# A change to a kernel

A Trainium2 kernel in raw Bass. Each change is traced through the code before it is run; then its result is given, and at the end why.

## The inputs

From the reference program:

~~~python
kernel_name = 'mk_flamingo_gated_d2_seqx_r8_6d8ba3'
~~~

The reference program's inputs, by name, type and shape:

~~~text
x: float32 [16, 128, 128]
ctx_1024: float32 [16, 77, 128]
g_xattn: float32 [2]
g_ffn: float32 [2]
L0_xattn_Wq: float32 [128, 128]
L0_xattn_bq: float32 [128]
L0_xattn_Wk: float32 [128, 128]
L0_xattn_bk: float32 [128]
L0_xattn_Wv: float32 [128, 128]
L0_xattn_bv: float32 [128]
L0_xattn_Wo: float32 [128, 128]
L0_xattn_bo: float32 [128]
L0_ffn_norm1_w: float32 [128]
L0_ffn_norm2_w: float32 [128]
L0_ffn_wq: float32 [128, 128]
L0_ffn_wk: float32 [128, 128]
L0_ffn_wv: float32 [128, 128]
L0_ffn_wo: float32 [128, 128]
L0_ffn_router_w: float32 [128, 8]
L0_ffn_sh_gate: float32 [128, 256]
L0_ffn_sh_up: float32 [128, 256]
L0_ffn_sh_down: float32 [256, 128]
L0_ffn_e_gate: float32 [8, 128, 256]
L0_ffn_e_up: float32 [8, 128, 256]
L0_ffn_e_down: float32 [8, 256, 128]
L1_xattn_w_sim: float32 [384]
L1_xattn_b_sim: float32 [1]
L1_xattn_W_qv: float32 [512, 128]
L1_xattn_b_qv: float32 [128]
L1_ffn_Wg: float32 [16, 128]
L1_ffn_We_gate: float32 [16, 64, 128]
L1_ffn_We_up: float32 [16, 64, 128]
L1_ffn_We_down: float32 [16, 128, 64]
L1_ffn_Ws_gate: float32 [256, 128]
L1_ffn_Ws_up: float32 [256, 128]
L1_ffn_Ws_down: float32 [128, 256]
L1_ffn_Wsg: float32 [1, 128]
~~~

## The kernel

This version passes the check below. Parts that the changes do not touch are left out, as marked.

~~~python
from contextlib import ExitStack
import concourse.bass as bass
from concourse import mybir
F32 = mybir.dt.float32
BF16 = mybir.dt.bfloat16
F32R = mybir.dt.float32r
I32 = mybir.dt.int32
U32 = mybir.dt.uint32
ALU = mybir.AluOpType
ACT = mybir.ActivationFunctionType
AX = mybir.AxisListType
P = 128
B = 16
D = 128
H = 16
# ... lines 16 to 19 left out
G = 4
GB = B // G
GT = GB * P
SCALE = float(DH) ** -0.5
LN_EPS = 1e-5
RMS_EPS = 1e-6
RSQRT_SEED = float(0x5F3759DF)
SLOT = 64
# ... lines 28 to 30 left out
NQS, NKS, NKT, NVZ = 4, 3, 3, 4
# ... lines 32 to 36 left out
HALVE = 2
SELECT_AT = (3, 6, 9)
def build(nc, a, out):
# ... lines 40 to 47 left out
    with ExitStack() as ctx:
# ... lines 49 to 52 left out
        PS = ctx.enter_context(nc.psum_tensor("PS", [P, 8, 512], F32))
# ... lines 54 to 57 left out
        stats = sb("stats", [P, B, 6])
        mean, var, rstd, nmr, r2 = (sb(n, [P, B]) for n in ("mean", "var", "rstd", "nmr", "r2"))
        t_a, t_b, t_c = (sb(n, [P, B]) for n in ("t_a", "t_b", "t_c"))
# ... lines 61 to 84 left out
        grstd, gnmr = sb("grstd", [P, 2 * GB]), sb("gnmr", [P, 2 * GB])
        LG = sb("LG", [P, B, E1 + 1])
        PR = sb("PR", [P, B, E0 + 1])
# ... lines 88 to 93 stand in the diff
        comb = sb("comb", [P, B, E1 + 1])
        combt = sb("combt", [P, B, E1 + 1])
        CS = sb("CS", [P, B, P], BF16)
# ... lines 97 to 100 left out
        BB = sb("BB", [P, P])
        bm, bs = sb("bm", [GB, 1]), sb("bs", [GB, 2])
# ... lines 103 to 106 left out
        less_half = sb("less_half", [P, 1])
        p_a, p_b, p_c, p_d = (sb(n, [P, B]) for n in ("p_a", "p_b", "p_c", "p_d"))
        with ExitStack() as early:
# ... lines 110 to 116 left out
            KS = [sbe(f"KS{u}", [P, H, SLOT], BF16) for u in range(2)]
            mxA = [sbe(f"mxA{u}", [P, GB, H]) for u in range(2)]
            tgbo = sbe("tgbo", [P, D])
            KS.append(sbe("KS2", [P, H, SLOT], BF16))
# ... lines 121 to 126 left out
            HALF = B // 2
            var2, rs2 = (sbe(n, [P, 2, 2, HALF]) for n in ("var2", "rs2"))
# ... lines 129 to 161 left out
        def stage(name, **by):
            made = {}
            for eng, names in by.items():
                for n in names.split():
                    made[n] = sem(f"{name}_{n}")
# ... lines 167 to 173 left out
        halved = sem("halved")
        turn_ps, turn_hi, turn_lo = sem("turn_ps"), sem("turn_hi"), sem("turn_lo")
        consts, pool_c, dve_c = sem("consts"), sem("pool_c"), sem("dve_c")
# ... lines 177 to 183 stand in the diff
                 for m in range(2)]
        r_chain = [sem(f"r{m}_chain") for m in range(2)]
        m_sem = stage("m", pe="bc g u down yn", act="silu hi yt", dve="scaled hid yx x st", pool="lo")
        c_sem = stage("c", pe="t s bt at bbt hq hc o", act="xt exp bexp at_sb hq_sb",
                      dve="xn e3 mx a bb bc hcr xh wb xu x mv", pool="cg xb sc")
# ... lines 189 to 211 left out
        def routed(p):
            return slice(0, GB) if p == 0 else slice(GB, B)
# ... lines 214 to 222 left out
        def batches(slot_of, first, last):
            for s in range(first, last):
                slot_of(lambda k: s + k if 0 <= s + k < B else None)
        def row(ap, n):
            return ap.rearrange("(a n) -> a n", a=1).broadcast_to([n, ap.shape[0]])
# ... lines 228 to 230 left out
        def _(sp):
            def tokens(g):
                sp.dma_start(X[:, g * GB:(g + 1) * GB, :], a["x"][g * GB:(g + 1) * GB].rearrange("b s d -> s b d")).then_inc(x_in[g], 16)
            def context(k):
                at = slice(k * B // 2, (k + 1) * B // 2)
# ... lines 236 to 290 left out
        def _(pool):
            for s in at_one["pool"]:
                pool.sem_inc(s, 1)
            n = [0]
            def step(ins):
                n[0] += 1
                ins.then_inc(pool_c, 1)
                pool.wait_ge(pool_c, n[0])
            step(pool.memset(identf[:], 0.0))
            step(pool.affine_select(out=identf[:], in_=identf[:], compare_op=ALU.not_equal, fill=1.0, base=0,
                                    pattern=[[-1, P]], channel_multiplier=1))
            step(pool.memset(hmask[:], 1.0))
            step(pool.affine_select(out=hmask[:], in_=hmask[:], compare_op=ALU.is_ge, fill=0.0, base=0,
                                    pattern=[[-DH, H]], channel_multiplier=1))
            pool.affine_select(out=hmask[:], in_=hmask[:], compare_op=ALU.is_ge, fill=0.0, base=DH - 1,
                               pattern=[[DH, H]], channel_multiplier=-1).then_inc(consts, 1)
            step(pool.tensor_copy(identb[:], identf[:]))
            for v in range(NVZ):
                pool.memset(VZ[v][:], 0.0)
            step(pool.memset(ones[:], 0.0))
            for j in range(HB):
                pool.memset(ones[:, j, DH * j:DH * j + DH], 1.0)
            for u in range(NQS):
                step(pool.memset(QS[u][:].bitcast(F32), 0.0))
            pool.memset(less_half[:], -0.5)
            for k, value in enumerate((LN_EPS, 1.5, -1.0)):
                pool.memset(few[:, k:k + 1], value)
            def moments(at, n):
                st = stats[:, at, :]
                pool.tensor_tensor(p_a[:, 0:n], st[:, :, 1], st[:, :, 4], ALU.add)
                pool.tensor_tensor(p_b[:, 0:n], st[:, :, 1], st[:, :, 4], ALU.subtract)
                step(pool.tensor_tensor(p_c[:, 0:n], st[:, :, 2], st[:, :, 5], ALU.add))
                pool.tensor_scalar(mean[:, at], p_a[:, 0:n], -0.5, None, ALU.mult)
                pool.tensor_scalar(p_c[:, 0:n], p_c[:, 0:n], 1.0 / D, None, ALU.mult)
                step(pool.tensor_tensor(p_b[:, 0:n], p_b[:, 0:n], p_b[:, 0:n], ALU.mult))
                step(pool.tensor_scalar(p_b[:, 0:n], p_b[:, 0:n], 0.25, None, ALU.mult))
                step(pool.tensor_tensor(var[:, at], p_b[:, 0:n], p_c[:, 0:n], ALU.add))
            def inverse_root(y, v, t):
                step(pool.tensor_tensor(y, v, less_half[:].broadcast_to([P, v.shape[1]]), ALU.pow))
                step(pool.tensor_tensor(t, y, y, ALU.mult))
                step(pool.tensor_tensor(t, t, v, ALU.mult))
                step(pool.tensor_scalar(t, t, -0.5, 1.5, ALU.mult, ALU.add))
                step(pool.tensor_tensor(y, y, t, ALU.mult))
            def first_scales(lo, hi):
                at, n = slice(lo * GB, hi * GB), (hi - lo) * GB
                pool.wait_ge(dve_c, hi)
                moments(at, n)
# ... lines 338 to 353 stand in the diff
                if g >= 2:
                    pool.wait_ge(a_sem["t"], g - 1)
                for j in range(GB):
                    b = g * GB + j
                    ins = pool.tensor_scalar(XGA[g % 2][:, j, :], X[:, b, :], rstd[:, b:b + 1], nmr[:, b:b + 1], ALU.mult, ALU.add)
                ins.then_inc(a_sem["xn"], 1)
            def bias_group(g):
                pool.wait_ge(a_sem["xn"], g + 1)
                Xg = X[:, g * GB:(g + 1) * GB, :]
                pool.tensor_tensor(Xg, Xg, tgbo[:].unsqueeze(1).broadcast_to([P, GB, D]), ALU.add).then_inc(a_sem["bias"], 1)
# ... lines 364 to 369 stand in the diff
            pool.wait_ge(bo_in, 16)
            step(pool.tensor_scalar(tgbo[:], bo_r[:], tg[:, 0:1], None, ALU.mult))
            bias_group(0)
            bias_group(1)
# ... lines 374 to 385 stand in the diff
                pool.memset(sel0[:].bitcast(F32), 0.0)
                step(pool.memset(sel1[:].bitcast(F32), 0.0))
                step(pool.tensor_copy(iota_e[:], iota_i[:]))
            def selectors(p):
                step(pool.affine_select(out=sel0[:], in_=sel0[:], compare_op=ALU.not_equal, fill=1.0,
                                        base=-PIECE * p, pattern=[[-1, E0], [0, P]], channel_multiplier=1))
                step(pool.affine_select(out=sel1[:, 0:NC1, :].rearrange("p c (a f) -> p c a f", a=2),
# ... lines 393 to 398 left out
                if p == 2:
                    ins.then_inc(consts, 1)
                else:
                    step(ins)
            n0 = NC0 + 2
            pieces = [(k, c) for k in range(3) for c in range(0, n0, HALVE)]
# ... lines 405 to 410 stand in the diff
                pool.wait_ge(b_sem["hk"], b + 1)
                step(pool.tensor_tensor(k, k, S[:, :, 16:24], ALU.subtract))
                step(pool.tensor_copy(S[:].rearrange("p h (c d) -> p h c d", c=2)[:, :, :, 8:16], k.unsqueeze(2).broadcast_to([P, H, 2, DH])))
                pool.tensor_tensor(S[:, :, 0:8], k, S[:, :, 8:16], ALU.subtract).then_inc(b_sem["split_k"], 1)
            def split_queries(b):
                q, S = T32[b % 2][:, 0, :].rearrange("p (h d) -> p h d", h=H), QS[b % NQS]
                pool.wait_ge(b_sem["hq"], b + 1)
                step(pool.tensor_tensor(q, q, S[:, :, 0:8], ALU.subtract))
                pool.memset(S[:, :, 48:50], 0.0)
                step(pool.tensor_copy(S[:, :, 32:48].rearrange("p h (c d) -> p h c d", c=2), q.unsqueeze(2).broadcast_to([P, H, 2, DH])))
                pool.tensor_tensor(S[:, :, 24:32], q, S[:, :, 32:40], ALU.subtract).then_inc(b_sem["split_q"], 1)
            def halves_of_weights(b):
                if b == 1:
# ... lines 424 to 430 stand in the diff
                    step(pool.tensor_copy(W0H[k][:, at, :], raw[k % 2][:, at, :]))
                    ins = pool.tensor_tensor(W0L[k][:, at, :], raw[k % 2][:, at, :], W0H[k][:, at, :].bitcast(F32), ALU.subtract)
                    if c + HALVE == n0:
                        ins.then_inc(halved, 1)
            def slot(of):
                if of(1) is not None:
                    split_keys(of(1))
                if of(3) is not None:
                    normalised(of(3))
                if of(1) is not None:
# ... lines 441 to 450 stand in the diff
                pool.wait_ge(b_sem["zs"], lo + n)
                pool.tensor_tensor(a_, st[:, :, 1], st[:, :, 1], ALU.mult)
                pool.tensor_tensor(b_, st[:, :, 4], st[:, :, 4], ALU.mult)
                step(pool.tensor_tensor(c_, st[:, :, 2], st[:, :, 5], ALU.add))
                pool.tensor_scalar(c_, c_, 1.0 / D, RMS_EPS, ALU.mult, ALU.add)
                step(pool.tensor_tensor(a_, a_, b_, ALU.add))
                step(pool.tensor_scalar(a_, a_, 0.5, None, ALU.mult))
                step(pool.tensor_tensor(a_, a_, c_, ALU.add))
                inverse_root(rstd[:, at], a_, b_)
                pool.sem_inc(r_sem[0]["scale"], 1)
# ... lines 461 to 482 left out
            def matching(g):
                y, v, h, t, less_mean = grstd[:], p_a[:, 0:2 * GB], p_b[:, 0:2 * GB], p_c[:, 0:2 * GB], p_d[:, 0:2 * GB]
# ... lines 485 to 487 left out
                def wide(c):
                    return c.broadcast_to([P, 2 * GB])
                def root(i=g):
                    pool.wait_ge(c_sem["mv"], i + 2)
                    pool.tensor_tensor(less_mean, gmoments[:, :, 0], wide(few[:, 2:3]), ALU.mult)
                    chained(i, 1, pool.tensor_tensor(v, gmoments[:, :, 1], wide(few[:, 0:1]), ALU.add))
                    pool.tensor_tensor(h, v, wide(less_half[:]), ALU.mult)
                    chained(i, 2, pool.tensor_tensor(y, v, wide(less_half[:]), ALU.pow))
                def better_root(i=g):
# ... lines 497 to 500 left out
                    pool.tensor_tensor(gnmr[:], less_mean, y, ALU.mult).then_inc(c_sem["sc"], 1)
# ... lines 502 to 504 left out
                def bias(j):
                    pool.wait_ge(c_sem["xn"], g + 2)
                    Xg = X[:, bass.ds(g * GB + j, 2), :]
                    pool.tensor_tensor(Xg, Xg, tgb[:].unsqueeze(1).broadcast_to([P, 2, D]), ALU.add).then_inc(c_sem["xb"], 1)
                of_end = ((21, lambda: root(G)), (21, lambda: better_root(G))) if is_last(g) else ()
                return by_chunk((2, lambda: context(0)), (4, lambda: context(2)), (5, root), (6, better_root), (8, lambda: bias(0)),
                                (10, lambda: bias(2)), *of_end, (23 if is_last(g) else 27, lambda: low_tokens(1, g)))
# ... lines 512 to 514 left out
        def _(act):
            for i, n in enumerate(("Wk", "Wv", "Wo", "Wq")):
                act.dma_start(w_nat[:, i, :], a["L0_xattn_" + n]).then_inc(wa_in, 16)
            for n, dst in (("bk", bk_c), ("bv", bv_c), ("bq", bq_c)):
# ... lines 519 to 522 left out
            for s in at_one["act"]:
                act.sem_inc(s, 1)
# ... lines 525 to 536 left out
            def folded_values(g):
                act.wait_ge(a_sem["v2"], g + 1)
                act.activation(V2[g], PS[:, 0, 0:2 * D].rearrange("p (k d) -> p k d", k=2), ACT.Copy).then_inc(a_sem["v2_sb"], 1)
            def turned_group(g):
                act.wait_ge(a_sem["t"], g + 1)
                if g >= 2:
                    act.wait_ge(a_sem["s"], g - 1)
                act.activation(XGTA[g % 2][:], PS[:, 7, :], ACT.Copy).then_inc(a_sem["xt"], 1)
# ... lines 545 to 553 left out
            turned_group(0)
# ... lines 555 to 558 left out
            turned_group(1)
            folded_keys(2)
            folded_values(2)
            turned_probabilities(0)
            exp_group(1)
            turned_group(2)
            folded_keys(3)
# ... lines 566 to 572 stand in the diff
                    act.wait_ge(b_sem["den"], 4 * (b - 1) + j + 1)
                act.activation(EX[j][:], PS[:, 2 + j % 2, :], ACT.Exp, scale=SCALE).then_inc(b_sem["exp"], 1)
            def turned_input(b):
                act.wait_ge(b_sem["t"], b + 1)
                if b >= 2:
                    act.wait_ge(b_sem["qkv"], b - 1)
                act.activation(XNT[b % 2][:], PS[:, 4, 3 * D:4 * D], ACT.Copy, scale=n1w[:]).then_inc(b_sem["xt"], 1)
            def turned_queries(b):
                act.wait_ge(b_sem["q_t"], b + 1)
                if b >= 2:
                    act.wait_ge(b_sem["s"], 4 * (b - 2) + 4)
                act.activation(QT[b % 2][:].rearrange("p c s -> p (c s)"), PS[:, 5, :].bitcast(BF16), ACT.Copy).then_inc(b_sem["q_sb"], 1)
            def turned_queries_less_maximum(b):
                act.wait_ge(b_sem["qm_t"], b + 1)
                if b >= 2:
                    act.wait_ge(b_sem["st"], 4 * (b - 2) + 4)
                act.activation(QM[b % 2][:].rearrange("p c s -> p (c s)"), PS[:, 6, :].bitcast(BF16), ACT.Copy).then_inc(b_sem["qm_sb"], 1)
            def high(dst, b, i, signal):
                act.wait_ge(b_sem["t32"], b + 1)
                act.activation(dst.rearrange("p h (c d) -> p h c d", c=3),
                               T32[b % 2][:, i, :].rearrange("p (h d) -> p h d", h=H).unsqueeze(2).broadcast_to([P, H, 3, DH]),
                               ACT.Copy).then_inc(signal, 1)
            def high_queries(b):
                if b >= NQS:
                    act.wait_ge(b_sem["qm_t"], b - NQS + 1)
                high(QS[b % NQS][:, :, 0:24], b, 0, b_sem["hq"])
            def high_keys(b):
                if b >= NKS:
                    act.wait_ge(b_sem["k_t"], b - NKS + 1)
                high(KS[b % NKS][:, :, 16:40], b, 1, b_sem["hk"])
# ... lines 603 to 626 left out
            def slot(of):
# ... lines 628 to 634 left out
                if of(4) is not None:
                    turned_input(of(4))
                if of(2) is not None:
                    turned_queries(of(2))
# ... lines 639 to 641 left out
                if of(3) is not None:
                    high_queries(of(3))
                if of(1) is not None:
                    turned_queries_less_maximum(of(1))
                if of(4) is not None:
                    high_keys(of(4))
# ... lines 648 to 658 stand in the diff
                base = g * n + OFF[m][0]
                start = isinstance(g, int) and m == 0 and g == 0
                def leading(k):
# ... lines 662 to 690 left out
            def matching(g):
                def xt():
                    act.wait_ge(c_sem["t"], g + 2)
                    act.wait_ge(c_sem["o"], g + 1)
                    act.activation(XGT[:], PS[:, 7, :], ACT.Copy).then_inc(c_sem["xt"], 1)
                def exps():
                    act.wait_ge(c_sem["mx"], g + 2)
                    for j in range(GB):
                        act.activation(AM[:, j, :], PS[:, 7, j * TC:(j + 1) * TC], ACT.Exp, bias=nmx[:, j:j + 1],
                                       accum_out=suma[:, j:j + 1]).then_inc(c_sem["exp"], 1)
                def bexp():
                    act.wait_ge(c_sem["bt"], g * 2 + 3)
                    act.activation(BB[0:GB, :], PS[0:GB, 5, 0:P], ACT.Exp, bias=bm[:], accum_out=bs[:, 0:1]).then_inc(c_sem["bexp"], 1)
                def at_sb():
                    act.wait_ge(c_sem["at"], g + 2)
# ... lines 706 to 716 left out
                return by_chunk((9, xt), (13, exps), (13, bexp), (16, at_sb), (17, hq_sb), (r[0], lambda: turned_tokens(1, g)),
# ... lines 718 to 728 left out
        def _(dve):
# ... lines 730 to 743 left out
            lnc = Chain(ln_chain, 0)
            def some(t, lo, n):
                return t[:, lo:lo + n]
            def rsqrt(dst, src, eps, chain=lnc, lo=0, n=B):
                ta, tb = some(t_a, lo, n), some(t_b, lo, n)
                chain(dve.tensor_scalar(ta, src, eps, None, ALU.add))
                chain(dve.tensor_scalar(dst.bitcast(I32), ta.bitcast(I32), -0.5, RSQRT_SEED, ALU.mult, ALU.add))
                for _ in range(3):
# ... lines 752 to 754 left out
            def moments(st=stats, chain=lnc, lo=0, n=B):
                ta, tb, tc, mn, vr = (some(t, lo, n) for t in (t_a, t_b, t_c, mean, var))
                st = st[:, lo:lo + n, :]
                chain(dve.tensor_tensor(ta, st[:, :, 1], st[:, :, 4], ALU.add))
                chain(dve.tensor_scalar(mn, ta, 0.5, None, ALU.mult))
                chain(dve.tensor_tensor(tb, st[:, :, 1], st[:, :, 4], ALU.subtract))
                chain(dve.scalar_tensor_tensor(out=tc, in0=tb, scalar=0.25, in1=tb, op0=ALU.mult, op1=ALU.mult))
                chain(dve.tensor_tensor(ta, st[:, :, 2], st[:, :, 5], ALU.add))
                chain(dve.scalar_tensor_tensor(out=vr, in0=ta, scalar=1.0 / D, in1=tc, op0=ALU.mult, op1=ALU.add))
            def scales(rs=rstd, nm=nmr, chain=lnc, lo=0, n=B):
                rs, nm = some(rs, lo, n), some(nm, lo, n)
                rsqrt(rs, some(var, lo, n), LN_EPS, chain, lo, n)
                chain(dve.scalar_tensor_tensor(out=nm, in0=some(mean, lo, n), scalar=-1.0, in1=rs, op0=ALU.mult, op1=ALU.mult))
            for s in at_one["dve"]:
                dve.sem_inc(s, 1)
            def first_stats(lo, hi):
                for g in range(lo, hi):
                    dve.wait_ge(x_in[g], 16)
                    for j in range(GB):
                        ins = dve.bn_stats(stats[:, g * GB + j, :], X[:, g * GB + j, :])
                    ins.then_inc(dve_c, 1)
            def first_scales(lo, hi):
                dve.wait_ge(dve_c, hi)
                moments(lo=lo * GB, n=(hi - lo) * GB)
                scales(lo=lo * GB, n=(hi - lo) * GB)
                dve.sem_inc(a_sem["ln"], 1)
            def masked_keys_values(g):
                if g == 0:
                    dve.wait_ge(bias_in, 16 * 3)
                    dve.wait_ge(consts, 1)
# ... lines 785 to 788 left out
                mask = hmask[:].unsqueeze(1).broadcast_to([P, GB * L, H])
                for to, off, bias in ((KA4[g % 2], 0, bk_c), (VA4[g % 2], GB * NK, bv_c)):
                    ins = dve.scalar_tensor_tensor(
                        out=to.rearrange("p b (l h) -> p (b l) h", h=H),
                        in0=PS[:, 5 + g % 2, off:off + GB * NK].rearrange("p (a h) -> p a h", h=H),
                        scalar=bias[:], in1=mask, op0=ALU.add, op1=ALU.mult)
                ins.then_inc(a_sem["kv_sb"], 1)
            def less_row_maximum(g):
                dve.wait_ge(a_sem["s"], g + 1)
                if g >= 2:
                    dve.wait_ge(a_sem["pt"], g - 1)
                S4 = PS[:, 2, 0:GB * NK]
                dve.tensor_reduce(mxA[g % 2][:], S4.rearrange("p (b l h) -> p b h l", b=GB, h=H), AX.X, ALU.max).then_inc(a_sem["mx"], 1)
                dve.wait_ge(a_sem["mx"], g + 1)
                dve.tensor_tensor(PA[g % 2], S4.rearrange("p (b l h) -> p b l h", b=GB, h=H),
                                  mxA[g % 2][:].unsqueeze(2).broadcast_to([P, GB, L, H]), ALU.subtract).then_inc(a_sem["d"], 1)
            def probabilities(g):
                dve.wait_ge(a_sem["e"], g + 1)
                dve.tensor_reduce(mxA[g % 2][:], PA[g % 2].rearrange("p b l h -> p b h l"), AX.X, ALU.add).then_inc(a_sem["sum"], 1)
                dve.wait_ge(a_sem["sum"], g + 1)
                dve.reciprocal(mxA[g % 2][:], mxA[g % 2][:]).then_inc(a_sem["den"], 1)
                dve.wait_ge(a_sem["den"], g + 1)
                dve.tensor_tensor(PA[g % 2], PA[g % 2], mxA[g % 2][:].unsqueeze(2).broadcast_to([P, GB, L, H]), ALU.mult).then_inc(a_sem["p"], 1)
            def attended(g):
                dve.wait_ge(a_sem["y"], g + 1)
                dve.wait_ge(a_sem["bias"], g + 1)
                Xg = X[:, g * GB:(g + 1) * GB, :]
                dve.scalar_tensor_tensor(out=Xg, in0=PS[:, 1, :].rearrange("p (b d) -> p b d", b=GB),
                                         scalar=tg[:, 0:1], in1=Xg, op0=ALU.mult, op1=ALU.add).then_inc(a_sem["x"], 1)
                dve.wait_ge(a_sem["x"], g + 1)
# ... lines 819 to 824 stand in the diff
            masked_keys_values(0)
            masked_keys_values(1)
            less_row_maximum(0)
            masked_keys_values(2)
            probabilities(0)
            less_row_maximum(1)
            masked_keys_values(3)
            dve.wait_ge(tg_ready, 1)
            attended(0)
# ... lines 834 to 843 stand in the diff
                dve.tensor_reduce(by_group[:, 4 * (j // 2):4 * (j // 2) + 4, j % 2], PS[:, j % 2, :].rearrange("p (h t) -> p h t", h=4),
                                  AX.X, ALU.max, negate=True).then_inc(b_sem["max"], 1)
            def maximum_in_pieces(b):
# ... lines 847 to 852 left out
            def queries_and_keys(b):
                dve.wait_ge(b_sem["qkv"], b + 1)
                if b >= 2:
                    dve.wait_ge(b_sem["split_k"], b - 1)
                    dve.wait_ge(b_sem["split_q"], b - 1)
                dve.tensor_scalar(T32[b % 2][:], PS[:, 4, 0:2 * D].rearrange("p (a d) -> p a d", a=2), r2[:, b:b + 1], None,
                                  ALU.mult).then_inc(b_sem["t32"], 1)
            def values_apart(b):
                dve.wait_ge(b_sem["qkv"], b + 1)
                if b >= NVZ:
                    dve.wait_ge(b_sem["den"], 4 * (b - NVZ) + 4)
                blocks = VZ[b % NVZ][:].rearrange("p (c x) -> p c x", c=HB)[:, :, 0:P]
                dve.tensor_scalar(blocks.rearrange("p c (j y) -> p c j y", j=HB)[:, :, :, 0:DH],
                                  PS[:, 4, 2 * D:3 * D].rearrange("p (c j d) -> p c j d", c=HB, j=HB), r2[:, b:b + 1], None,
                                  ALU.mult).then_inc(b_sem["v"], 1)
            def turned_keys(b):
                dve.wait_ge(b_sem["k_t"], b + 1)
                if b >= NKT:
                    dve.wait_ge(b_sem["st"], 4 * (b - NKT) + 4)
                dve.tensor_copy(KT[b % NKT][:].rearrange("p c s -> p (c s)"), PS[:, 6, :].bitcast(BF16)).then_inc(b_sem["k_sb"], 1)
            def context(b):
                dve.wait_ge(b_sem["den"], 4 * b + 4)
# ... lines 875 to 882 left out
            def token_stats(b):
                dve.wait_ge(b_sem["z"], b + 1)
                dve.bn_stats(stats[:, b, :], Z[:, b, :]).then_inc(b_sem["zs"], 1)
            R0 = r_sem[0]
            ROOT = rstd[:, 0:GB]
            def mean_squares():
                ta, tb, st = t_a[:, 0:GB], t_b[:, 0:GB], stats[:, 0:GB, :]
                dve.wait_ge(b_sem["zs"], GB)
                dve.tensor_tensor(tb, st[:, :, 1], st[:, :, 1], ALU.mult)
                lnc(dve.tensor_tensor(ta, st[:, :, 2], st[:, :, 5], ALU.add))
                lnc(dve.tensor_scalar(ta, ta, 1.0 / D, RMS_EPS, ALU.mult, ALU.add))
                lnc(dve.scalar_tensor_tensor(out=ta, in0=tb, scalar=0.5, in1=ta, op0=ALU.mult, op1=ALU.add))
            def first_root():
                ta, tb, st = t_a[:, 0:GB], t_b[:, 0:GB], stats[:, 0:GB, :]
                lnc(dve.scalar_tensor_tensor(out=tb, in0=st[:, :, 4], scalar=0.5, in1=st[:, :, 4], op0=ALU.mult, op1=ALU.mult))
                lnc(dve.tensor_tensor(ta, ta, tb, ALU.add))
                lnc(dve.tensor_scalar(ROOT.bitcast(I32), ta.bitcast(I32), -0.5, RSQRT_SEED, ALU.mult, ALU.add))
            def better_root():
                ta, tb = t_a[:, 0:GB], t_b[:, 0:GB]
                lnc(dve.scalar_tensor_tensor(out=tb, in0=ROOT, scalar=-0.5, in1=ROOT, op0=ALU.mult, op1=ALU.mult))
                lnc(dve.tensor_tensor(tb, tb, ta, ALU.mult))
                lnc(dve.scalar_tensor_tensor(out=ROOT, in0=tb, scalar=1.5, in1=ROOT, op0=ALU.add, op1=ALU.mult))
# ... lines 905 to 927 left out
            def places(p):
# ... lines 929 to 935 left out
                dve.wait_ge(consts, 3)
                io = iota_e[:, 0:E0].unsqueeze(1).broadcast_to([P, nb, E0])
                for k, to in ((0, comb), (1, combt)):
                    C0(dve.tensor_tensor(to[:, at, 0:E0], io, topf[:, at, k:k + 1].broadcast_to([P, nb, E0]), ALU.is_equal))
            def difference_of_two(p):
                at = routed(p)
                e, t = PR[:, at, :], t_b[:, at]
# ... lines 943 to 949 left out
            def weights_in_place(p):
# ... lines 951 to 956 left out
                C0(dve.tensor_tensor(cm, cm, wsel[:, at, 0:1].broadcast_to([P, nb, E0]), ALU.mult))
                C0(dve.tensor_tensor(ct, ct, wsel[:, at, 1:2].broadcast_to([P, nb, E0]), ALU.mult))
                C0(dve.tensor_tensor(cm, cm, ct, ALU.add))
            def weights_in_pieces(p):
                at = routed(p)
                cm = comb[:, at, 0:E0]
                high, middle, low = (CS[:, at, k * PIECE:k * PIECE + E0] for k in range(3))
# ... lines 964 to 969 left out
            def slot(of):
# ... lines 971 to 992 left out
                if of(6) is not None:
                    queries_and_keys(of(6))
# ... lines 995 to 1002 left out
                if of(3) == B - 1:
                    logits_of_group(0)
                    less_largest(0)
# ... lines 1006 to 1020 stand in the diff
            def logits_of(m, C, nb):
                EW = (E0, E1 + 1)[m]
                C(dve.tensor_copy(LG[:, 0:nb, 0:EW], PS[:, RB[m][0], 0:nb * EW].rearrange("p (b e) -> p b e", b=nb)))
# ... lines 1024 to 1027 left out
            def two_largest(m, C, nb):
# ... lines 1029 to 1032 left out
                C(dve.tensor_copy(topf[:, 0:nb, :], topi[:, 0:nb, 0:2]))
            def places_of_two(m, C, nb):
                E = (E0, E1)[m]
                dve.wait_ge(consts, 3)
                io = iota_e[:, 0:E].unsqueeze(1).broadcast_to([P, nb, E])
                for k, to in ((0, comb), (1, combt)):
                    C(dve.tensor_tensor(to[:, 0:nb, 0:E], io, topf[:, 0:nb, k:k + 1].broadcast_to([P, nb, E]), ALU.is_equal))
            def weighted_places(m, C, nb):
                E = (E0, E1)[m]
                cm, ct = comb[:, 0:nb, 0:E], combt[:, 0:nb, 0:E]
                for k, to in ((0, cm), (1, ct)):
                    C(dve.tensor_tensor(to, to, wsel[:, 0:nb, k:k + 1].broadcast_to([P, nb, E]), ALU.mult))
# ... lines 1045 to 1054 left out
            def in_pieces(m, g, C, nb):
# ... lines 1056 to 1059 left out
                for p in range(3):
                    piece = CS[:, 0:nb, p * PIECE:p * PIECE + EW]
# ... lines 1062 to 1092 left out
            def residual(m, g):
# ... lines 1094 to 1102 left out
                if of_first:
# ... lines 1104 to 1107 left out
                    ins.then_inc(S["st"], 1)
# ... lines 1109 to 1117 left out
            def matching(g):
# ... lines 1119 to 1123 left out
                def norm(i=g):
                    dve.wait_ge(S["st"], 1 + (min(i + 1, G) if isinstance(i, int) else i + 1))
# ... lines 1126 to 1129 left out
                    ins.then_inc(c_sem["mv"], 1)
                def xn():
                    dve.wait_ge(c_sem["hc"], g + 1)
                    dve.wait_ge(c_sem["sc"], g + 2)
                    norm_group(XG, 0, c_sem["xn"])
                def e3():
                    dve.wait_ge(c_sem["xt"], g + 2)
# ... lines 1137 to 1139 left out
                def mx():
# ... lines 1141 to 1144 left out
                    dve.scalar_tensor_tensor(out=bt[:], in0=PS[:, 7, GB * TC:GB * TC + GB], scalar=bsim_c[:], in1=nmx[:],
                                             op0=ALU.add, op1=ALU.subtract).then_inc(c_sem["mx"], 1)
                def bmax():
                    dve.wait_ge(c_sem["bt"], g * 2 + 2)
                    dve.tensor_reduce(bm[:], PS[0:GB, 5, 0:P], AX.X, ALU.max, negate=True).then_inc(c_sem["bt"], 1)
                def soft():
                    dve.wait_ge(c_sem["exp"], g * GB + GB + 1)
                    CC(dve.reciprocal(rca[:], suma[:]))
                    dve.tensor_tensor(AM, AM, rca[:].unsqueeze(2).broadcast_to([P, GB, TC]), ALU.mult).then_inc(c_sem["a"], 1)
                    dve.wait_ge(c_sem["bexp"], g + 2)
                    CC(dve.reciprocal(bs[:, 1:2], bs[:, 0:1]))
                    dve.tensor_scalar(BB[0:GB, :], BB[0:GB, :], bs[:, 1:2], None, ALU.mult).then_inc(c_sem["bb"], 1)
# ... lines 1157 to 1182 left out
                def hn():
                    dve.wait_ge(c_sem["sc"], g + 3)
# ... lines 1185 to 1208 left out
        def _(pe):
            for s in at_one["pe"]:
                pe.sem_inc(s, 1)
            pe.wait_ge(consts, 1)
# ... lines 1213 to 1221 left out
            def keep_going(n, to):
                for _ in range(n):
                    pe.transpose(to, identf[:], identf[:])
            def keys_values(g):
                pe.wait_ge(pre_sb, g + 2)
                if g >= 2:
                    pe.wait_ge(a_sem["kv_sb"], g - 1)
# ... lines 1229 to 1231 left out
            def fold_keys(g):
                pe.wait_ge(a_sem["kv_sb"], g + 1)
                if g >= 1:
                    pe.wait_ge(a_sem["v2_sb"], g)
# ... lines 1236 to 1242 left out
            def turn_group(g):
                pe.wait_ge(a_sem["xn"], g + 1)
                if g >= 1:
                    pe.wait_ge(a_sem["xt"], g)
                for j in range(GB):
                    ins = pe.transpose(PS[:, 7, j * P:(j + 1) * P], XGA[g % 2][:, j, :], identf[:])
                ins.then_inc(a_sem["t"], 1)
            def strided_scores(g):
                if g == 0:
                    pe.wait_ge(a_sem["bq"], 1)
                    pe.wait_ge(pre_sb, 5)
                else:
                    pe.wait_ge(a_sem["d"], g)
                pe.wait_ge(a_sem["kq_sb"], g + 1)
                pe.wait_ge(a_sem["xt"], g + 1)
                pe.matmul(PS[:, 2, 0:GB * NK], BQ[:], KA4[g % 2], start=True, stop=False)
                for j in range(GB):
                    ins = pe.matmul(PS[:, 2, j * NK:(j + 1) * NK], XGTA[g % 2][:, j * P:(j + 1) * P], KQ[g][:, j, :],
                                    start=False, stop=(j == GB - 1))
                ins.then_inc(a_sem["s"], 1)
            def turn_probabilities(g):
                pe.wait_ge(a_sem["p"], g + 1)
                if g >= 1:
                    pe.wait_ge(a_sem["pt_sb"], g)
                for k in range(2):
                    ins = pe.transpose(PS[:, 3, k * P:(k + 1) * P], PA[g % 2][:, 2 * k:2 * k + 2, :, :].rearrange("p b l h -> p (b l h)"),
                                       identf[:])
                ins.then_inc(a_sem["pt"], 1)
            def attend(g):
                pe.wait_ge(a_sem["pt_sb"], g + 1)
                pe.wait_ge(a_sem["v2_sb"], g + 1)
                if g >= 1:
                    pe.wait_ge(a_sem["x"], g)
                for u in range(2):
                    r = slice(NK * u, NK * (u + 1))
                    if u == 1:
                        pe.wait_ge(a_sem["y_half"], g + 1)
                    for k in range(2):
                        ins = pe.matmul(PS[:, 1, (2 * k + u) * D:(2 * k + u + 1) * D], PAT[g % 2][r, k * P:(k + 1) * P], V2[g][r, k, :],
                                        start=True, stop=True)
                    ins.then_inc(a_sem["y_half"] if u == 0 else a_sem["y"], 1)
# ... lines 1284 to 1287 left out
            turn_group(0)
            strided_scores(0)
# ... lines 1290 to 1292 left out
            turn_group(1)
            strided_scores(1)
# ... lines 1295 to 1297 left out
            turn_probabilities(0)
            attend(0)
            turn_group(2)
            fold_keys(3)
            fold_values(3)
# ... lines 1303 to 1313 stand in the diff
                if b == 0 and j == 0:
                    pe.wait_ge(a_sem["v2_sb"], G)
                if b == 0 and j == 1:
# ... lines 1317 to 1322 left out
                of_head = slice(SLOT * (j % 2), SLOT * (j % 2) + SLOT)
# ... lines 1324 to 1327 left out
            def scores_t(b, j):
# ... lines 1329 to 1336 left out
                of_head = slice(SLOT * (j % 2), SLOT * (j % 2) + SLOT)
# ... lines 1338 to 1340 left out
                ins.then_inc(b_sem["st"], 1)
            def values(b, j):
                pe.wait_ge(b_sem["exp"], 4 * b + j + 1)
                if j == 0:
                    pe.wait_ge(b_sem["v"], b + 1)
                    pe.wait_ge(a_sem["xt"], G)
# ... lines 1347 to 1351 left out
            def denominators(b, j):
# ... lines 1353 to 1355 left out
                ins.then_inc(b_sem["den"], 1)
# ... lines 1357 to 1361 left out
            def turn_keys(b):
                pe.wait_ge(b_sem["split_k"], b + 1)
                if b >= 1:
                    pe.wait_ge(b_sem["k_sb"], b)
                if b >= 2:
                    pe.wait_ge(b_sem["qm_sb"], b - 1)
                turn(KS[b % NKS], 6, b_sem["k_t"])
            def turn_queries(b):
                pe.wait_ge(b_sem["split_q"], b + 1)
                if b >= 1:
                    pe.wait_ge(b_sem["q_sb"], b)
                turn(QS[b % NQS], 5, b_sem["q_t"])
# ... lines 1374 to 1379 left out
            def turn_input(b):
                pe.wait_ge(b_sem["xn"], b + 1)
                if b >= 1:
                    pe.wait_ge(b_sem["v"], b)
                    pe.wait_ge(b_sem["t32"], b)
                pe.transpose(PS[:, 4, 3 * D:4 * D], Z[:, b, :], identf[:]).then_inc(b_sem["t"], 1)
            def project(b):
                pe.wait_ge(b_sem["xt"], b + 1)
                pe.matmul(PS[:, 4, 0:3 * D], XNT[b % 2][:], wqkv[:], start=True, stop=True).then_inc(b_sem["qkv"], 1)
# ... lines 1389 to 1408 left out
            def turn_weights(k, bank, lo, n):
# ... lines 1410 to 1412 left out
                for j in range(n):
                    ins = pe.transpose(PS[:, bank, :].bitcast(BF16)[:, j * P:(j + 1) * P], CS[:, lo + j, :], identb[:])
                ins.then_inc(r_sem[0]["ct"], 1)
            def slot(of):
# ... lines 1417 to 1424 left out
                if of(5) is not None:
                    project(of(5))
# ... lines 1427 to 1449 left out
                if of(4) is not None:
                    turn_keys(of(4))
                if of(6) is not None:
                    turn_input(of(6))
                if of(4) is not None:
                    turn_queries(of(4))
# ... lines 1456 to 1468 stand in the diff
            pe.wait_ge(r_sem[0]["low"], 2)
            pe.wait_ge(halved, 3)
            S = m_sem
# ... lines 1472 to 1494 left out
            def chunks(m, g, inserts):
# ... lines 1496 to 1507 left out
                for c in range(n):
# ... lines 1509 to 1514 left out
                    if start and c == 0:
                        turn_weights(0, 4, 0, GB)
                        pe.wait_ge(consts, 3)
# ... lines 1518 to 1549 left out
            def matching(g):
                def t():
                    pe.wait_ge(c_sem["xn"], g + 2)
# ... lines 1553 to 1555 left out
                def sims():
                    pe.wait_ge(c_sem["e3"], g + 2)
                    pe.wait_ge(c_sem["xt"], g + 2)
# ... lines 1559 to 1562 left out
                def bts():
                    pe.wait_ge(c_sem["mx"], g + 2)
# ... lines 1565 to 1571 left out
                    ins.then_inc(c_sem["at"], 1)
                def bbts():
                    pe.wait_ge(c_sem["bb"], g + 2)
                    pe.wait_ge(r_sem[1]["ct_sb"], g + 1)
                    pe.transpose(PS[:, 5, P:2 * P], BB[:], identf[:]).then_inc(c_sem["bbt"], 1)
# ... lines 1577 to 1636 left out
~~~

## The check

Each version is built for the chip and then run in the instruction-level simulator with its race detector on. The run must end, and the outputs must be finite and agree with the reference within bounds. A version can fail by a data race, a semaphore race, a deadlock, NaN or inf, wrong values, a read of memory that it has not written, or a refusal by the build. The simulator fills memory that was never written with NaN and refuses most reads of bytes that still belong to an earlier tile.

## Change 1, to the kernel above

~~~diff
--- before.py
+++ after.py
@@ -88,6 +88,7 @@
         top = sb("top", [P, B, 8])
         topi = sb("topi", [P, B, 8], U32)
         topf = sb("topf", [P, B, 2])
+        amoments = topf
         iota_i = sb("iota_i", [P, E1], I32)
         iota_e = sb("iota_e", [P, E1])
         wsel = sb("wsel", [P, B, 2])
@@ -177,7 +178,7 @@
         tg_ready, pre_ps, pre_sb = sem("tg_ready"), sem("pre_ps"), sem("pre_sb")
         out_done = sem("out_done")
         a_sem = {n: sem(f"a_{n}") for n in ("t", "kv", "kq", "v2", "s", "pt", "y", "y_half", "xt", "kq_sb", "v2_sb", "e", "pt_sb",
-                                            "ln", "kv_sb", "mx", "d", "sum", "den", "p", "x", "st", "xn", "bq", "bias")}
+                                            "ln", "kv_sb", "mx", "d", "sum", "den", "p", "x", "st", "mv", "sc", "xn", "bq", "bias")}
         b_sem = {n: sem(f"b_{n}") for n in ("t", "qkv", "k_t", "q_t", "s", "qm_t", "st", "den", "wo", "xt", "hq", "hk", "q_sb", "qm_sb", "exp",
                                             "t32", "v", "k_sb", "max", "m", "rden", "ct", "z", "zs", "xn", "split_k", "split_q")}
         r_sem = [stage(f"r{m}", pe="t lg ct", act="ht ct_sb", dve="h e1 e2 cs" + " lg_sb top" * (m == 0), pool="low" + " scale" * (m == 0))
@@ -338,16 +339,22 @@
                 step(pool.tensor_scalar(p_a[:, 0:n], var[:, at], LN_EPS, None, ALU.add))
                 inverse_root(rstd[:, at], p_a[:, 0:n], p_b[:, 0:n])
                 step(pool.tensor_tensor(nmr[:, at], mean[:, at], rstd[:, at], ALU.mult))
-            def scales_of_half(k):
-                at = slice(k * HALF, (k + 1) * HALF)
-                pool.wait_ge(a_sem["st"], 2 * k + 2)
-                moments(at, HALF)
-                pool.tensor_scalar(var2[:, k, 0, :], var[:, at], LN_EPS, None, ALU.add)
-                step(pool.tensor_scalar(var2[:, k, 1, :], var[:, at], 1.0 + RMS_EPS, LN_EPS * RMS_EPS, ALU.mult, ALU.add))
-                inverse_root(rs2[:, k].rearrange("p a b -> p (a b)"), var2[:, k].rearrange("p a b -> p (a b)"), p_d[:])
-                pool.tensor_tensor(nmr[:, at], mean[:, at], rs2[:, k, 0, :], ALU.mult)
-                step(pool.tensor_tensor(p_a[:, 0:HALF], var2[:, k, 0, :], rs2[:, k, 0, :], ALU.mult))
-                step(pool.tensor_tensor(r2[:, at], p_a[:, 0:HALF], rs2[:, k, 1, :], ALU.mult))
+            def scales_of_group(g):
+                at = slice(g * GB, (g + 1) * GB)
+                v, r = var2[:, 0, :, at], rs2[:, 0, :, at]
+                t = p_d[:, 0:2 * GB].rearrange("p (a b) -> p a b", a=2)
+                pool.wait_ge(a_sem["mv"], g + 1)
+                pool.tensor_scalar(mean[:, at], amoments[:, at, 0], -1.0, None, ALU.mult)
+                pool.tensor_scalar(v[:, 0, :], amoments[:, at, 1], LN_EPS, None, ALU.add)
+                step(pool.tensor_scalar(v[:, 1, :], amoments[:, at, 1], 1.0 + RMS_EPS, LN_EPS * RMS_EPS, ALU.mult, ALU.add))
+                step(pool.tensor_tensor(r, v, less_half[:].unsqueeze(1).broadcast_to([P, 2, GB]), ALU.pow))
+                step(pool.tensor_tensor(t, r, r, ALU.mult))
+                step(pool.tensor_tensor(t, t, v, ALU.mult))
+                step(pool.tensor_scalar(t, t, -0.5, 1.5, ALU.mult, ALU.add))
+                step(pool.tensor_tensor(r, r, t, ALU.mult))
+                pool.tensor_tensor(nmr[:, at], mean[:, at], r[:, 0, :], ALU.mult)
+                step(pool.tensor_tensor(p_a[:, 0:GB], v[:, 0, :], r[:, 0, :], ALU.mult))
+                step(pool.tensor_tensor(r2[:, at], p_a[:, 0:GB], r[:, 1, :], ALU.mult))
             def normalised_group(g):
                 if g == 0:
                     pool.wait_ge(a_sem["ln"], 1)
@@ -364,6 +371,10 @@
             normalised_group(0)
             pool.wait_ge(bias_in, 16 * 3)
             pool.tensor_copy(BQ[:], bq_c[:].broadcast_to([P, P])).then_inc(a_sem["bq"], 1)
+            for u in range(NKS):
+                step(pool.memset(KS[u][:].bitcast(F32), 0.0))
+                step(pool.memset(KS[u][:, :, 48:50], 1.0))
+            pool.sem_inc(consts, 1)
             first_scales(1, G)
             normalised_group(1)
             pool.wait_ge(tg_ready, 1)
@@ -374,12 +385,6 @@
             for g in range(2, G):
                 normalised_group(g)
                 bias_group(g)
-            pool.memset(BB[:], 0.0)
-            for u in range(NKS):
-                step(pool.memset(KS[u][:].bitcast(F32), 0.0))
-                pool.memset(KS[u][:, :, 48:50], 1.0)
-            step(pool.memset(CS[:].bitcast(F32), 0.0))
-            pool.memset(bm[:], 0.0).then_inc(consts, 1)
             def clear_selectors():
                 pool.iota(iota_i[:], pattern=[[1, E1]], base=0, channel_multiplier=0).then_inc(pool_c, 1)
                 n[0] += 1
@@ -405,6 +410,8 @@
             per_batch = -(-len(pieces) // (B - 2))
             def normalised(b):
                 k, i = b // HALF, b % HALF
+                if b == HALF:
+                    pool.wait_ge(a_sem["sc"], 1)
                 pool.tensor_scalar(Z[:, b, :], X[:, b, :], rs2[:, k, 0, i:i + 1], nmr[:, b:b + 1], ALU.mult, ALU.add).then_inc(b_sem["xn"], 1)
             def split_keys(b):
                 k, S = T32[b % 2][:, 1, :].rearrange("p (h d) -> p h d", h=H), KS[b % NKS]
@@ -424,7 +431,7 @@
                     clear_selectors()
                 if b in SELECT_AT:
                     selectors(SELECT_AT.index(b))
-                for k, c in pieces[b * per_batch:(b + 1) * per_batch]:
+                for k, c in pieces[max(b - 2, 0) * per_batch:max(b - 1, 0) * per_batch]:
                     at = slice(c, c + HALVE)
                     if c == 0:
                         pool.wait_ge(raw_in[k], 32)
@@ -441,10 +448,14 @@
                     split_queries(of(1))
                 if of(0) is not None:
                     halves_of_weights(of(0))
-            scales_of_half(0)
-            batches(slot, -3, 1)
-            scales_of_half(1)
-            batches(slot, 1, B)
+            scales_of_group(0)
+            batches(slot, -3, -1)
+            pool.memset(BB[:], 0.0)
+            step(pool.memset(CS[:].bitcast(F32), 0.0))
+            step(pool.memset(bm[:], 0.0))
+            batches(slot, -1, 0)
+            scales_of_group(1)
+            batches(slot, 0, B)
             def token_scales(lo, n):
                 at = slice(lo, lo + n)
                 st, a_, b_, c_ = stats[:, at, :], p_a[:, 0:n], p_b[:, 0:n], p_c[:, 0:n]
@@ -566,7 +577,6 @@
             folded_values(3)
             turned_probabilities(1)
             exp_group(2)
-            turned_group(3)
             def exp(b, j):
                 act.wait_ge(b_sem["st"], 4 * b + j + 1)
                 if b >= 1:
@@ -648,11 +658,20 @@
                 if of(3) == B - 1:
                     turned_tokens(0, 0)
             act.wait_ge(small_in, 16 * 7)
+            turned_input(0)
+            turned_group(3)
+            high_keys(0)
+            turned_input(1)
             turned_probabilities(2)
+            high_queries(0)
             exp_group(3)
-            batches(slot, -4, -2)
+            high_keys(1)
+            turned_input(2)
+            turned_queries(0)
             turned_probabilities(3)
-            batches(slot, -2, B)
+            high_queries(1)
+            high_keys(2)
+            batches(slot, -1, B)
             S = m_sem
             def chunks(m, g, inserts):
                 n, per = NCH[m], MOE[m]["per"]
@@ -819,6 +838,10 @@
                 for j in range(GB):
                     ins = dve.bn_stats(stats[:, g * GB + j, :], X[:, g * GB + j, :])
                 ins.then_inc(a_sem["st"], 1)
+                dve.wait_ge(a_sem["st"], g + 1)
+                for j in range(GB):
+                    ins = dve.bn_aggr(amoments[:, g * GB + j, :], stats[:, g * GB + j, :])
+                ins.then_inc(a_sem["mv"], 1)
             first_stats(0, 1)
             first_scales(0, 1)
             first_stats(1, G)
@@ -834,10 +857,6 @@
             probabilities(1)
             less_row_maximum(2)
             attended(1)
-            probabilities(2)
-            less_row_maximum(3)
-            attended(2)
-            dve.wait_ge(consts, 2)
             def row_maximum(b, j):
                 dve.wait_ge(b_sem["s"], 4 * b + j + 1)
                 by_group = nmax[b % 2][:].rearrange("p (c u) -> p c u", u=2)
@@ -1006,15 +1025,35 @@
                     places(0)
                 if of(2) == B - 1:
                     difference_of_two(0)
+            def second_half_scales():
+                v, r, at = var2[:, 1].rearrange("p a b -> p (a b)"), rs2[:, 1].rearrange("p a b -> p (a b)"), slice(HALF, B)
+                t, c = t_b[:], t_c[:, 0:HALF]
+                dve.wait_ge(a_sem["mv"], G)
+                dve.tensor_scalar(var2[:, 1, 0, :], amoments[:, at, 1], LN_EPS, None, ALU.add)
+                lnc(dve.tensor_scalar(var2[:, 1, 1, :], amoments[:, at, 1], 1.0 + RMS_EPS, LN_EPS * RMS_EPS, ALU.mult, ALU.add))
+                lnc(dve.tensor_scalar(r.bitcast(I32), v.bitcast(I32), -0.5, RSQRT_SEED, ALU.mult, ALU.add))
+                for _ in range(3):
+                    lnc(dve.scalar_tensor_tensor(out=t, in0=r, scalar=-0.5, in1=r, op0=ALU.mult, op1=ALU.mult))
+                    lnc(dve.tensor_tensor(t, t, v, ALU.mult))
+                    lnc(dve.scalar_tensor_tensor(out=r, in0=t, scalar=1.5, in1=r, op0=ALU.add, op1=ALU.mult))
+                dve.scalar_tensor_tensor(out=nmr[:, at], in0=amoments[:, at, 0], scalar=-1.0, in1=rs2[:, 1, 0, :], op0=ALU.mult, op1=ALU.mult)
+                lnc(dve.tensor_tensor(c, var2[:, 1, 0, :], rs2[:, 1, 0, :], ALU.mult))
+                lnc(dve.tensor_tensor(r2[:, at], c, rs2[:, 1, 1, :], ALU.mult))
+                dve.sem_inc(a_sem["sc"], 1)
+            dve.wait_ge(consts, 2)
             queries_and_keys(0)
             values_apart(0)
-            probabilities(3)
+            probabilities(2)
+            less_row_maximum(3)
             queries_and_keys(1)
             values_apart(1)
+            attended(2)
             turned_keys(0)
+            probabilities(3)
+            queries_and_keys(2)
             attended(3)
-            queries_and_keys(2)
             batches(slot, -3, -1)
+            second_half_scales()
             dve.wait_ge(small_in, 16 * 7)
             dve.tensor_scalar(tgb[:], bqv_r[:], tg[:, 1:2], None, ALU.mult)
             batches(slot, -1, B)
@@ -1303,11 +1342,6 @@
             turn_probabilities(1)
             strided_scores(2)
             attend(1)
-            turn_group(3)
-            turn_probabilities(2)
-            strided_scores(3)
-            attend(2)
-            keep_going(4, PS[:, 4, 0:P])
             pe.wait_ge(consts, 2)
             pe.wait_ge(wb_in, 16 * (2 + HB + HB * HB))
             def scores(b, j):
@@ -1456,13 +1490,20 @@
                 if of(3) == B - 1:
                     pe.wait_ge(wr_in, 16 * 3)
                     logits(0, 0)
-            batches(slot, -6, -5)
-            pe.wait_ge(a_sem["xt"], G)
-            keep_going(6, PS[:, 7, 2 * P:3 * P])
-            batches(slot, -5, -4)
+            turn_input(0)
+            turn_group(3)
+            pe.wait_ge(a_sem["v2_sb"], G)
+            keep_going(4, PS[:, 0, 0:P])
+            project(0)
+            strided_scores(3)
+            turn_input(1)
+            turn_probabilities(2)
+            project(1)
+            attend(2)
+            turn_keys(0)
+            turn_input(2)
+            turn_queries(0)
             turn_probabilities(3)
-            keep_going(6, PS[:, 7, 2 * P:3 * P])
-            batches(slot, -4, -3)
             attend(3)
             batches(slot, -3, B)
             pe.wait_ge(b_sem["max"], 4 * B)
~~~

### Trace

1. Hunks in order.
 - `amoments = topf` ([P,16,2] F32). `a_sem` gains `mv` and `sc`.
 - Pool: `scales_of_half` becomes `scales_of_group` (amoments, mean, var2/rs2 half 0, p_a, p_d, nmr, r2).
 - The KS memsets and the second `consts` increment move before `first_scales(1, G)`. The BB, CS and bm memsets move between slots -2 and -1.
 - `normalised(8)` waits for `sc`. The weight pieces shift by two batches.
 - ACT: the startup slots are unrolled among groups 2 and 3.
 - DVE: `bn_aggr` in `attended`, new `second_half_scales`, startup reordered.
 - PE: startup unrolled, `keep_going` moved to bank 0, several waits moved.

2. Moments. `attended(g)` increments `st`, waits `st >= g+1`, then runs `bn_aggr` from stats [P,6] into amoments [P,2] for 4 batches, with `mv` on the last. Does anything still need the old stats? Pool's `moments` in `first_scales(1, G)` reads them. `attended(0)` waits `bias >= 1`, and `bias_group(0)` comes after that call and its steps, so the overwrite is ordered. The later writer of topf sits in the routing, past `consts >= 3` but for its first write, which comes after DVE's `split_k` waits; Pool raises both after its amoments reads of the same batches.

3. `scales_of_group` for g=0 and g=1 gives `at` = 0:4 and 4:8. `var2[:, 0, :, at]` is [P,2,4]; `p_d[:, 0:8]` viewed as (2,4) matches, and `less_half` [P,1] unsqueezed and broadcast to [P,2,4] matches. All operands are SBUF, legal for Pool. `mean` is negated, so nmr = -mean*r. r2 = v0*r0*r1, the old formula. The unstepped `mean` and `v[:, 0, :]` writes precede stepped instructions on the same partitions, hence the same cores.

4. Who uses which half? Slots -3, -2 and -1 run `normalised(0)`, (1), (2); `scales_of_group(1)` runs next; slot 0 runs `normalised(3)` and slot 1 `normalised(4)`. Batch 3 is in group 0 and batch 4 in group 1, so both are ready. X for batches 4..7 is final at `mv >= 2`. `normalised(8)` at slot 5 waits for `sc`, raised once after DVE has seen `mv >= 4`.

5. `second_half_scales`: v and r are [P,16], t_b is [P,16], t_c is cut to 8. Is the unchained nmr write finished when `sem_inc(sc)` fires? Two later DVE instructions are chained with waits, and VectorE is strict FIFO, so it has completed. Is Pool still reading nmr[8:16] in `normalised_group(2)` or (3)? `attended(3)` waits `bias >= 4`, and `bias_group(3)` waits `a xn >= 4`, so those reads are over. r2[8:16] is read only by DVE itself, after the chain.

6. `consts`: hmask gives 1, the KS part gives 2 after its steps, selector p=2 gives 3. All come from Pool in order. The CS and BB memsets are stepped before 3, and the DVE routing waits for 3 before writing CS. BB and bm are used later still.

7. Pieces: b=0 and 1 take [0:0], b=2 takes [0:per], b=15 takes [13per:14per]. With per = ceil(len/14), all are covered and `halved` reaches 3.

8. Unrolled lists. ACT slots -4..-2 held turned_input 0,1,2; high_keys 0,1,2; high_queries 0,1; turned_queries 0. All nine appear once, in that relative order. PE slots -6..-4 held turn_input 0,1,2; project 0,1; turn_keys 0; turn_queries 0. All appear.

9. Deadlock walk.
 - PE `turn_input(0)` needs xn 1 (Pool after mv 1).
 - `turn_group(3)` needs a xt 3, from ACT `turned_group(2)`, which is earlier.
 - ACT passes `exp_group(2)` (d 3 from `less_row_maximum(2)`), then `turned_input(0)`, then `turned_group(3)`.
 - PE `project(0)` and `strided_scores(3)` (d 3, xt 4) follow. DVE passes `queries_and_keys(0)`, `values_apart(0)`, `probabilities(2)`, `less_row_maximum(3)`.
 - PE `turn_input(1)` has v 1 and t32 1; `turn_probabilities(2)` has p 3. ACT `high_keys(0)`, `turned_input(1)`, `turned_probabilities(2)`. PE `project(1)`, `attend(2)`.

10. Continuing. DVE `queries_and_keys(1)`, `values_apart(1)`, `attended(2)`, then `turned_keys(0)` needs k_t 1, from split_k 1, from hk 1, all reachable. PE `turn_input(2)` needs xn 3, after `split_keys(0)`. `turn_queries(0)` needs hq 1, given by ACT right after `turned_probabilities(2)`. `turn_probabilities(3)` needs p 4, whose e 4 comes from `exp_group(3)` with d 4. Now DVE runs `queries_and_keys(2)` before `attended(3)`: it needs qkv 3 from `project(2)`, issued in slot -3 after `attend(3)`. `attend(3)` needs only x 3 and pt_sb 4, so no cycle appears in the printed lines.

11. PSUM bank 4: `turn_input(0)` now comes before `strided_scores(3)` and its wait `kq_sb >= 4`. Could ACT still be reading a group 3 fold there? Which bank `fold_keys` uses is left out. `attend(1)` waits `pt_sb >= 2`, from `turned_probabilities(1)`, which ACT issues after `folded_keys(3)` and `folded_values(3)`; ScalarE is strict FIFO, so those reads have finished. Bank 0 for `keep_going` is also guarded by `v2_sb >= G`. `turn_input(1)` waits for v 1 and t32 1, and `project` for xt, so three engines do not meet in bank 4.

12. Banks 5 and 6 were last read by `masked_keys_values(2)` and `masked_keys_values(3)`, before `attended(0)`; `attend(1)` waits x 1. Bank 2: `strided_scores(3)` waits d 3. Bank 7: `turn_group(3)` waits xt 3, and `values` keeps `a xt >= G`, so dropping the separate wait is harmless. T32[0] is rewritten by `queries_and_keys(2)` after split_k 1 and split_q 1.

13. KA4, VA4, PA and V2 are views whose storage is left out. KS is cleared earlier, and KT[0], QT[0] and T32 are written earlier relative to groups 2 and 3. Whether they share bytes cannot be read here; nothing printed shows an overlap. The SP order behind `wb_in`, now awaited before group 3, is also unseen.

14. Weighing: no fault follows from the printed lines. The riskiest new access is `turn_input(0)` into bank 4, closed by `pt_sb >= 2` plus ACT order; next is nmr[8:16] written by DVE, closed by `bias >= 4`. Hidden aliasing leaves some chance of a data race. A pass is forecast.

Verdict before the run: it passes the check (chance of passing: 73 in 100).

### Result

The version passed the check. It also gave the right result on a Trainium2 chip.

## Why change 1 passed

A near version failed with a data race:

~~~text
PsumBankConflict: PSUM bank conflict (core 0): Activation READ(PS) and the earlier PE WRITE(PS) both use PSUM bank 4, partitions 0-31, and nothing orders them: the earlier instruction is PE instruction #87 and engine Activation is only synchronized with PE instructions through #79.
Prior Instruction I-4757 :  PE Matmult out=[dt.float32@PS_set+2048:[[4096, 128], [1, 128]]] in=[dt.float32@identf_set:[[128, 128], [1, 128]], dt.float32@identf_set:[[128, 128], [1, 128]]] start_tensor_calc=True stop_tensor_calc=True is_transpose=True tile_size=(128, 128) tile_position=(0, 0) 
[cut]
~~~

From that version to this one:

~~~diff
--- before.py
+++ after.py
@@ -1493,5 +1493,6 @@
             turn_input(0)
             turn_group(3)
-            keep_going(4, PS[:, 4, 0:P])
+            pe.wait_ge(a_sem["v2_sb"], G)
+            keep_going(4, PS[:, 0, 0:P])
             project(0)
             strided_scores(3)
~~~

The weakest place is bank 4 just after `turn_input(0)`. ACT's `turned_input(0)` waits only for `b_sem["t"]` to reach 1 and then reads `PS[:, 4, 3 * D:4 * D]`. Any later PE write to bank 4 must wait for that read.

In the near version `keep_going(4, PS[:, 4, 0:P])` stood after `turn_input(0)` and `turn_group(3)`, with no wait on that read. The message shows this: an `identf` by `identf` transpose into `PS_set+2048`, which is 4 × 512, column 0 of bank 4. Activation is synchronized through PE #79 and the write is #87. The gap of 8 fits four transposes of `turn_group(3)` plus four of `keep_going`; #79 is likely `turn_input(0)`. The columns are disjoint, but the message and the PSUM page of the Trainium skill both judge by bank and partitions, not by address.

Here the filler writes `PS[:, 0, 0:P]`. ACT's last fold read of bank 0 is closed by `pe.wait_ge(a_sem["v2_sb"], G)`. The next bank 4 write is `project(0)`, which waits for `b_sem["xt"]` to reach 1, the end of ACT's read. Before change 1 the bank 4 filler preceded every `turn_input`, so no `turned_input` read could overlap it.

The trace in hindsight. Step 11 covers the deciding bank. It names the new bank 0 guard and `project`'s wait on `xt`, but never asks why the filler left bank 4; its main worry there was an older fold read.

Two of the steps are loose. Step 6 calls the `BB` memset stepped: `pool.memset(BB[:], 0.0)` has no `step`, and it is covered by the stepped `CS` memset behind it. Step 10 says that `attend(3)` needs only `x` 3 and `pt_sb` 4: it also waits for `v2_sb` to reach 4, which PE has already awaited before the filler. The semaphore walk, the piece counts (0, 0, then up to 14 × per), the nine ACT and seven PE unrolled calls all recount correctly.

Step 2's "past `consts >= 3`" rests on left-out lines: the first writer of `topf` is not printed. Step 13 rests on unprinted storage for `KA4`, `VA4`, `PA` and `V2`, and on the `wb_in` order. The pass reports no fault from either, and the chip gave the right result.

To carry over. When filler transposes are moved in PE order, check every engine's outstanding reads of the target PSUM bank, including reads of other columns, and find the wait that orders each one before the filler.
